# A change to a kernel

A Trainium2 kernel in raw Bass. Each change is traced through the code before it is run; then its result is given, and at the end why.

## The inputs

From the reference program:

~~~python
kernel_name = 'mk_decoder_postln_d1_seqx_r4_22a964'
~~~

The reference program's inputs, by name, type and shape:

~~~text
x: float32 [32, 256, 256]
ctx_1024: float32 [32, 120, 256]
L0_attn_latent_w: float32 [256, 72]
L0_attn_latent_b: float32 [72]
L0_attn_Wd_w: float32 [16, 256, 72]
L0_attn_Wd_b: float32 [16, 72]
L0_attn_out_w: float32 [1152, 256]
L0_attn_out_b: float32 [256]
L0_xattn_Wq: float32 [256, 16, 64]
L0_xattn_Wk: float32 [256, 16, 64]
L0_xattn_Wv: float32 [256, 16, 64]
L0_xattn_Wo: float32 [16, 64, 256]
L0_ffn_gate_w: float32 [16, 256]
L0_ffn_Wg: float32 [16, 512, 256]
L0_ffn_Wu: float32 [16, 512, 256]
L0_ffn_Wd: float32 [16, 256, 512]
L0_ffn_Ws_g: float32 [512, 256]
L0_ffn_Ws_u: float32 [512, 256]
L0_ffn_Ws_d: float32 [256, 512]
~~~

## The kernel

This version passes the check below. Parts that the changes do not touch are left out, as marked.

~~~python
from collections import namedtuple
from contextlib import ExitStack
import numpy as np
import concourse.bass as bass
from concourse import mybir
F32 = mybir.dt.float32
F32R = mybir.dt.float32r
U32 = mybir.dt.uint32
ALU = mybir.AluOpType
ACT = mybir.ActivationFunctionType
AXIS = mybir.AxisListType
P = 128
B, T, C = 32, 256, 256
H, L = 16, 72
S, DH = 120, 64
E, F = 16, 512
CAP = int(T * 2.0 / E)
KC = C // P
TT = T // P
NP = H // 2
SEQS = 4
# ... lines 22 to 30 left out
N_W = 2 * KC * F + F // P * C
# ... lines 32 to 35 left out
CROSS_SCALE = float(DH) ** -0.5
# ... lines 37 to 47 left out
def upto(J, g, per=1, more=0):
    return J * (BODY * per) + (per * (g + 1) + more)
def upto_seq(J, b, per=1, more=0):
    return J * (SEQS * per) + (per * (b + 1) + more)
def upto_pair(J, pr, per=1, more=0):
    return J * (SEQS // 2 * per) + (per * (pr + 1) + more)
def upto_two(J, b, per=1, more=0):
# ... lines 55 to 63 left out
def over_bodies(eng, body, first, end, after, begin=0):
    for J in range(begin, first):
# ... lines 66 to 69 left out
    for J in range(end, after):
# ... lines 71 to 80 left out
class Alloc:
# ... lines 82 to 85 left out
    def sb(self, name, shape, dt=F32):
        return self.ctx.enter_context(self.nc.sbuf_tensor(f"{self.tag}_{name}", shape, dt))
    def split(self, name, shape):
        return self.sb(name + "_hi", shape, F32R), self.sb(name + "_lo", shape, F32R)
    def sem(self, name):
        self.sems.append(self.nc.alloc_semaphore(name=f"{self.tag}_{name}"))
        return self.sems[-1]
# ... lines 93 to 95 left out
def f32(ap):
    return ap.bitcast(F32)
QT = H * L // P
DIRECT = 6
OW_RING = 3
SA_BODY = 32
SA_BODIES = B * NP // SA_BODY
SA_GROUPS = SA_BODY // (2 * NP)
GROUP = 2 * NP
GROUPS = B // 2
def upto_slot(J, g, per=1, more=0):
    return J * (SA_BODY * per) + (per * (g + 1) + more)
def upto_group(J, c, per=1, more=0):
    return J * (SA_GROUPS * per) + (per * (c + 1) + more)
def upto_row(J, c, i, per=1, more=0):
    return J * (2 * SA_GROUPS * per) + (per * (2 * c + i + 1) + more)
def upto_tile(J, t, per=1, more=0):
# ... lines 113 to 125 left out
def moves(piece):
    _, first, end, _ = piece
    return 1 + (end > REST) + (first < REST)
TILE_MOVES = [sum(moves(piece) for piece in pieces(j)) for j in range(QT)]
def moved(J, t):
    later, t = divmod(t, SA_GROUPS * QT)
# ... lines 132 to 137 stand in the diff
        self.shapes = {n: [P, NP, C] if n == "wo" else [P, KC, H * DH] for n in CROSS}
        wo_raw = al.sb("wo_raw", [P, KC * H * DH])
        self.x_raw = al.sb("x_raw", [P, 2, TT, C])
        self.cT_raw = al.sb("cT_raw", [P, KC, 2, S])
        with ExitStack() as lent:
            self.w = {n: tuple(lent.enter_context(al.nc.sbuf_tensor(f"cross_{n}_{part}", self.shapes[n], F32R)) for part in ("hi", "lo"))
                      for n in CROSS}
# ... lines 145 to 156 stand in the diff
    q = al.sb("q", [P, RING, 2, 2, 2, T], F32R)
    kvT = al.sb("kvT", [P, 2, T])
    kvT_a, kvT_b = al.sb("kvT_a", [P, 2, 2, T], F32R), al.sb("kvT_b", [P, 2, 2, T], F32R)
    wd_hi, wd_lo = al.split("wd", [P, KC, H * L])
    lw_hi, lw_lo = al.split("lw", [P, KC, P])
    xT_raw = al.sb("xT_raw", [P, KC, 2, T])
    ow = al.sb("ow", [P, 2, H * C], F32R)
    qbias, lbias, hbias = al.sb("qbias", [P, QT]), al.sb("lbias", [P, 1]), al.sb("hbias", [P, DIRECT])
# ... lines 165 to 170 left out
    with ExitStack() as first:
        first.enter_context(nc.sbuf_tensor("sa_between", [P, (RING + 4) * 2 * 3 * P - 2 * KC * DIRECT * P], F32))
        wh_hi, wh_lo = (first.enter_context(nc.sbuf_tensor(f"sa_wh_{n}", [P, KC, DIRECT * P], F32R)) for n in ("hi", "lo"))
        wd_raw = first.enter_context(nc.sbuf_tensor("sa_wd_raw", [P, KC, H * L], F32))
        lw_raw = first.enter_context(nc.sbuf_tensor("sa_lw_raw", [P, KC, P], F32))
        wh_raw = first.enter_context(nc.sbuf_tensor("sa_wh_raw", [P, KC, DIRECT * P], F32))
        used = KC * (H * L + P + DIRECT * P)
        first.enter_context(nc.sbuf_tensor("sa_below", [P, 4 * RING * T + 2 * TT * C - used], F32))
# ... lines 179 to 189 left out
    Q, SC, TR, PV, O = bank[0], bank[1:3], bank[3:5], bank[5], bank[6:8]
# ... lines 191 to 200 left out
    lw_in, bias_in, w_hi, w_lo, const = al.sem("lw_in"), al.sem("bias_in"), al.sem("w_hi"), al.sem("w_lo"), al.sem("const")
# ... lines 202 to 206 left out
    x1_out, o_mm, o_read = cross.x1_out, cross.o_mm, cross.o_read
    q_in = [al.sem(f"q_in{i}") for i in range(2)]
# ... lines 209 to 214 left out
    q_mm, qhi_done, qlo_done = al.sem("q_mm"), al.sem("qhi_done"), al.sem("qlo_done")
    s_mm, s_read, exp_done = al.sem("s_mm"), al.sem("s_read"), al.sem("exp_done")
# ... lines 217 to 219 left out
    st_done, mv_done, ve_done, rstd_done, x1_done = (
        al.sem("st_done"), al.sem("mv_done"), al.sem("ve_done"), al.sem("rstd_done"), al.sem("x1_done"))
# ... lines 222 to 224 left out
    def wh_part(n):
        return slice(n * 2 * P, (n + 1) * 2 * P)
    KV_MM, KV_TR = 0, 1
    Q_SLOT, Q_SLOT_FIRST = (2, 3, 5, 6, 8, 9, 11, 12, 14), (None, None, None, 6, 8, 10, 12, 13, 14)
    HEAD_SLOT = (1, 2, 7)
    SPLITS = ("lw", None), ("wh", 0), ("wh", 1), ("wd", 1), ("wh", 2), ("wd", 2), ("wd", 3), ("wd", 0)
    SPLIT_SLOT = {2: 0, 3: 2, 4: 3, 5: 6, 6: 8, 7: 9}
    SPLIT_BEFORE = {3: 4, 4: 6, 5: 6, 6: 7, 7: 7, 8: 7, QT: 8}
    X_NEXT, X_SPLIT = 3, (8, 11)
# ... lines 234 to 247 stand in the diff
        def load_wd(n):
            sp.dma_start(wd_raw[:, :, wd_part(n)], d["wd"].rearrange("(k p) n -> p k n", p=P)[:, :, wd_part(n)]).then_inc(wd_in[n], 16)
        def load_xT(J, c):
# ... lines 251 to 262 left out
        sp.sem_inc(q_in[0], 16 * (TILE_MOVES[0] + TILE_MOVES[2]))
        sp.sem_inc(q_in[1], 16 * (TILE_MOVES[1] + sum(moves(piece) for piece in pieces(3) if piece[0] < DIRECT)))
# ... lines 265 to 270 left out
        load_wd(0)
        load_ow(1)
        load_ow(2)
# ... lines 274 to 287 stand in the diff
            c, u = m // GROUP, m % GROUP
            t = tile_at(J, m)
            if t is not None and group_exists(J, c):
                j = t % QT
                need_alone(sp, qlo_done, upto_tile(J, t), spare_sp)
                need(sp, s_mm, upto_slot(J, c * GROUP + 2 * (pieces(j)[-1][0] // 2 - RING) + 1, 2))
                for h, lo, end, row in pieces(j):
# ... lines 295 to 298 left out
                    sp.dma_start(f32(q[lo:end, r, hh]), f32(q_tile[row:row + n, t % 2])).then_inc(landed, 16)
                    if end > REST:
                        at = max(lo, REST)
                        sp.dma_start(f32(q[L + at - REST:L + end - REST, r, hh, 0]),
                                     f32(q_tile[row + at - lo:row + n, t % 2, 0])).then_inc(landed, 16)
                    if lo < REST:
                        to = min(end, REST)
                        sp.dma_start(f32(q[AT + lo:AT + to, r, hh, 1]), f32(q_tile[row:row + to - lo, t % 2, 0])).then_inc(landed, 16)
# ... lines 307 to 313 left out
                        load_ow(p)
            if isinstance(J, int) and J == 0 and m == WO_LOAD:
                sp.dma_start(cross.raw[-1], d["wo"]).then_inc(cross.w_in[-1], 16)
# ... lines 317 to 323 stand in the diff
    def gpsimd(pool):
        pool.memset(mask[:], 0.0).then_inc(const, 1)
        pool.memset(half[:], -0.5).then_inc(const, 1)
        pool.memset(minus_low[:], -1.0).then_inc(const, 1)
        pool.memset(f32(kvT_b[:]), 0.0).then_inc(const, 1)
        pool.wait_ge(const, 4)
        pool.memset(f32(q[64:96, :, :, 1]), 0.0).then_inc(const, 1)
        pool.wait_ge(const, 5)
        pool.affine_select(out=minus_low[:], in_=minus_low[:], compare_op=ALU.is_ge, fill=0.0, base=-L,
                           pattern=[[0, 1]], channel_multiplier=1).then_inc(const, 1)
        pool.affine_select(out=mask[:, 0], in_=mask[:, 0], compare_op=ALU.is_ge, fill=MASKED, base=0,
                           pattern=[[-1, P]], channel_multiplier=1).then_inc(const, 1)
        pool.affine_select(out=mask[:, 2], in_=mask[:, 2], compare_op=ALU.is_ge, fill=MASKED, base=0,
                           pattern=[[-1, P]], channel_multiplier=1).then_inc(const, 1)
        pool.wait_ge(const, 8)
        def split_x(J, c, i):
            need(pool, xhi_done, upto_row(J, c, i))
            pool.tensor_tensor(x_lo[:, c % 2, :, i], xT_raw[:, :, i], f32(x_hi[:, c % 2, :, i]), ALU.subtract).then_inc(xlo_done, 1)
        def slot(J, m):
            for h, r, hh in heads_at(J, m):
                pool.wait_ge(head_hi, h + 1)
                pool.tensor_scalar(q[AT:AT + REST, r, hh, 1], f32(q[0:REST, r, hh, 0]), 1.0, 1.0, ALU.mult, ALU.mult).then_inc(head_dup, 1)
                pool.wait_ge(head_dup, h + 1)
            g = m - IL
            if slot_exists(J, g):
                r = g % RING
                need_alone(pool, inv_done, upto_slot(J, g), spare_pool)
                for hh in range(2):
                    pool.tensor_scalar(prob[:, r, hh, 0:P], prob[:, r, hh, 0:P], inverse[:, r, 2 * hh:2 * hh + 1],
                                       1.0, ALU.mult, ALU.mult)
                    pool.tensor_scalar(prob[:, r, hh, P:3 * P], prob[:, r, hh, P:3 * P],
                                       inverse[:, r, 2 * hh + 1:2 * hh + 2], 1.0, ALU.mult, ALU.mult).then_inc(p_done, 1)
            g = m - PL
            if slot_exists(J, g):
# ... lines 358 to 360 left out
                pool.tensor_scalar(y_lo[AT:AT + REST, r], f32(y_hi[0:REST, r]), 1.0, 1.0, ALU.mult, ALU.mult).then_inc(ydup_done, 1)
                need(pool, ydup_done, upto_slot(J, g))
            c, u = m // GROUP, m % GROUP
            if u == KV_MM and group_exists(J, c):
                need(pool, p_done, upto_slot(J, m - IL, 2))
                need_alone(pool, kvTa_done, upto_group(J, c), spare_pool)
                pool.tensor_scalar(kvT_b[0:L, c], f32(kvT_a[0:L, c]), 1.0, 1.0, ALU.mult, ALU.mult).then_inc(kvTb_done, 1)
                need(pool, kvTb_done, upto_group(J, c, 2, -1))
                pool.tensor_tensor(kvT_b[AT:AT + REST, c], kvT[0:REST], f32(kvT_b[0:REST, c]), ALU.subtract).then_inc(kvTb_done, 1)
# ... lines 370 to 376 stand in the diff
                    pool.tensor_scalar(x1[:, i, t], res[:, i, t], meanvar[:, i, t, 0:1], rstd[:, i, t:t + 1],
                                       ALU.subtract, ALU.mult).then_inc(x1_done, 1)
            for c, i in due(J, m, RES):
                if isinstance(J, int) and J * SA_GROUPS + c == 0 and i == 0:
                    pool.wait_ge(obias_in, 16)
                need(pool, res_in[i], upto_group(J, c, 16))
                for t in range(TT):
                    pool.tensor_tensor(x_res[:, i, t], x_res[:, i, t], obias[:], ALU.add).then_inc(xres_done, 1)
                need(pool, xres_done, upto_row(J, c, i, TT))
            for c, i in due(J, m, RSTD):
                need(pool, ve_done, upto_row(J, c, i))
                pool.tensor_tensor(rstd[:, i], var_eps[:, i], half[:], ALU.pow).then_inc(rstd_done, 1)
        return slot
    def tensor(pe):
        first_use = {KV_MM: (w_lo, 1), HEAD_SLOT[0]: (w_lo, 2), HEAD_SLOT[1]: (w_lo, 3)}
        pe.sem_inc(q_mm, DIRECT // 2)
        def slot(J, m):
            if isinstance(J, int) and J == 0 and m in first_use:
                pe.wait_ge(*first_use[m])
# ... lines 396 to 489 left out
    def scalar(act):
        def split_weight(k):
            name, n = SPLITS[k]
            if name == "lw":
                act.wait_ge(lw_in, 16)
                act.activation(lw_hi[:], lw_raw[:], ACT.Copy).then_inc(w_hi, 1)
            elif name == "wh":
                act.wait_ge(wh_in[n], 16)
                act.activation(wh_hi[:, :, wh_part(n)], wh_raw[:, :, wh_part(n)], ACT.Copy).then_inc(w_hi, 1)
            else:
                act.wait_ge(wd_in[n], 16)
                act.activation(wd_hi[:, :, wd_part(n)], wd_raw[:, :, wd_part(n)], ACT.Copy).then_inc(w_hi, 1)
        def split_ow(p):
            part, raw = ow_pair(p)
            act.wait_ge(ow_in[p % OW_RING], 32 * (p // OW_RING + 1))
            act.activation(part, raw, ACT.Copy).then_inc(owhi_done, 1)
        def split_x(J, c, i):
# ... lines 507 to 521 stand in the diff
        split_x(0, 0, 1)
        split_weight(1)
        split_ow(0)
        act.wait_ge(bias_in, 48)
        def slot(J, m):
            c, u = m // GROUP, m % GROUP
# ... lines 528 to 547 left out
            if slot_exists(J, g):
                r = g % RING
                need(act, pv_mm, upto_slot(J, g))
                if first_body(J) and g == 0:
                    act.wait_ge(w_lo, len(SPLITS))
                need(act, o_mm, upto_slot(J, g - RING))
                act.activation(y_hi[:, r].rearrange("l h t -> l (h t)"), PV[:], ACT.Copy).then_inc(yhi_done, 1)
            g = m - TL
            if slot_exists(J, g):
                r = g % 2
                for hh in range(2):
                    need(act, p_tr, upto_slot(J, g, 2, hh - 1))
# ... lines 560 to 567 stand in the diff
                act.activation(kv_hi[:, c].rearrange("p i t l -> p (i t l)"), kv_bank(J, c)[:], ACT.Copy).then_inc(kvhi_done, 1)
            g = m - SL
            if slot_exists(J, g):
                r = g % RING
                for hh in range(2):
                    for t in range(TT):
                        n = 2 * hh + t
                        need(act, s_read, upto_slot(J, g, 4, n - 3))
                        cols = slice(0, P) if t == 0 else slice(P, 3 * P)
                        act.activation(prob[:, r, hh, cols], prob[:, r, hh, cols], ACT.Exp, bias=shift[:, r, n:n + 1],
                                       scale=-1.0, accum_out=total[:, r, n:n + 1]).then_inc(exp_done, 1)
            if u in X_SPLIT and group_exists(J, c + 1):
                split_x(J, c + 1, X_SPLIT.index(u))
            if first_body(J):
                for k, at in SPLIT_SLOT.items():
                    if m == at:
# ... lines 584 to 591 stand in the diff
            name, n = SPLITS[k]
            hi, lo, raw, cols = {"lw": (lw_hi, lw_lo, lw_raw, slice(None)), "wh": (wh_hi, wh_lo, wh_raw, n is not None and wh_part(n)),
                                 "wd": (wd_hi, wd_lo, wd_raw, n is not None and wd_part(n))}[name]
            dve.wait_ge(w_hi, k + 1)
            dve.tensor_tensor(lo[:, :, cols], raw[:, :, cols], f32(hi[:, :, cols]), ALU.subtract).then_inc(w_lo, 1)
        def split_ow(p):
            part, raw = ow_pair(p)
# ... lines 599 to 610 stand in the diff
        dve.sem_inc(qlo_done, DIRECT // 2)
        split_first_x(0)
        split_weight(0)
        split_first_x(1)
        split_weight(1)
        dve.wait_ge(const, 8)
        split_ow(0)
        def slot(J, m):
# ... lines 619 to 637 left out
            for h, r, hh in heads_at(J, m):
                dve.wait_ge(head_hi, h + 1)
                dve.scalar_tensor_tensor(out=q[0:L, r, hh, 1].rearrange("p i t -> p (i t)"), in0=HEAD[h][0:L], scalar=hbias[0:L, h:h + 1],
                                         in1=f32(q[0:L, r, hh, 0].rearrange("p i t -> p (i t)")),
                                         op0=ALU.add, op1=ALU.subtract).then_inc(head_lo, 1)
            t = tile_at(J, m)
            if t is not None and group_exists(J, c):
                j = t % QT
                need(dve, qhi_done, upto_tile(J, t))
                dve.scalar_tensor_tensor(out=q_tile[:, t % 2, 1].rearrange("p i t -> p (i t)"), in0=Q[:], scalar=qbias[:, j:j + 1],
                                         in1=f32(q_tile[:, t % 2, 0].rearrange("p i t -> p (i t)")),
                                         op0=ALU.add, op1=ALU.subtract).then_inc(qlo_done, 1)
            if u == KV_MM and group_exists(J, c):
                need(dve, kvT_done, upto_group(J, c, 2))
                dve.scalar_tensor_tensor(out=kvT_a[:, c], in0=f32(kvT_a[:, c]), scalar=minus_low[:, 0:1], in1=kvT[:],
                                         op0=ALU.mult, op1=ALU.add).then_inc(kvTa_done, 1)
            g = m - PL
            if slot_exists(J, g):
                r = g % RING
                need(dve, yhi_done, upto_slot(J, g))
                dve.tensor_tensor(y_lo[0:AT, r].rearrange("l h t -> l (h t)"), PV[0:AT, :],
                                  f32(y_hi[0:AT, r].rearrange("l h t -> l (h t)")), ALU.subtract).then_inc(ylo_done, 1)
            g = m - TL
            if slot_exists(J, g):
                r = g % 2
                for hh in range(2):
# ... lines 664 to 677 stand in the diff
                                  x_res[:, i].rearrange("p t c -> p (t c)"), ALU.add).then_inc(o_read, 1)
            for c, i in due(J, m, STATS):
                need(dve, o_read, upto_row(J, c, i))
                for t in range(TT):
                    dve.bn_stats(stats[:, i, t], res[:, i, t]).then_inc(st_done, 1)
                need_alone(dve, st_done, upto_row(J, c, i, TT), spare_dve)
                for t in range(TT):
                    dve.bn_aggr(meanvar[:, i, t], stats[:, i, t]).then_inc(mv_done, 1)
                need(dve, mv_done, upto_row(J, c, i, TT))
                dve.tensor_scalar(var_eps[:, i], meanvar[:, i, :, 1], EPS, None, ALU.add).then_inc(ve_done, 1)
            if first_body(J):
                for k, at in SPLIT_SLOT.items():
                    if m == at:
# ... lines 691 to 698 stand in the diff
            "p_tr": Later(p_tr, 2 * B * NP), "pv_mm": Later(pv_mm, B * NP), "xhi_done": Later(xhi_done, B), "kvhi_done": Later(kvhi_done, GROUPS),
            "qhi_done": Later(qhi_done, QT * GROUPS), "yhi_done": Later(yhi_done, B * NP), "kvTa_done": Later(kvTa_done, GROUPS),
            "kv_done": Later(kv_done, GROUPS), "qlo_done": Later(qlo_done, QT * GROUPS), "ylo_done": Later(ylo_done, B * NP),
            "inv_done": Later(inv_done, B * NP), "st_done": Later(st_done, B * TT), "mv_done": Later(mv_done, B * TT),
            "ve_done": Later(ve_done, B), "rstd_done": Later(rstd_done, B), "xres_done": Later(xres_done, B * TT), "x1_done": Later(x1_done, B * TT)}
    return Engines(sync, gpsimd, tensor, scalar, vector), done
def cross_attention(nc, al, bank, ident, weight_of, token_of, first, cross, d):
    al.sb("cross", [P, len(CROSS) * 2 * KC * H * DH])
# ... lines 707 to 712 left out
    v_hi, v_lo = al.split("v", [S, 2, NP, 3 * DH])
    k_hi, k_lo = al.split("k", [P, 2, NP, 2 * S])
# ... lines 715 to 730 left out
    value, index = al.sb("value", [SEQS * E, CAP]), al.sb("index", [SEQS * E, CAP], U32)
    index_f = al.sb("index_f", [SEQS * E, CAP])
    x_res, res = al.sb("x_res", [P, TT, C]), al.sb("res", [P, TT, C])
    stats, meanvar = al.sb("stats", [P, TT, 6]), al.sb("meanvar", [P, TT, 2])
    var_eps, rstd = al.sb("var_eps", [P, TT]), al.sb("rstd", [P, TT])
    x2 = al.sb("x2", [P, 2, TT, C])
# ... lines 737 to 747 stand in the diff
    x_in, c_in, res_in = cross.x_in, cross.c_in, al.sem("res_in")
    x2_out, x2T_out, o_mm, o_read, col_done = first.x2_out, first.x2T_out, first.o_mm, first.o_read, first.col_done
    chi_done, clo_done = al.sem("chi_done"), al.sem("clo_done")
    x_tr, xThi_done, xTlo_done = al.sem("x_tr"), al.sem("xThi_done"), al.sem("xTlo_done")
    v_mm, vhi_done, vlo_done = al.sem("v_mm"), al.sem("vhi_done"), al.sem("vlo_done")
    k_mm, khi_done, klo_done = al.sem("k_mm"), al.sem("khi_done"), al.sem("klo_done")
    q_mm, qhi_done, qlo_done = al.sem("q_mm"), al.sem("qhi_done"), al.sem("qlo_done")
    s_mm, max_done, exp_done = al.sem("s_mm"), al.sem("max_done"), al.sem("exp_done")
# ... lines 756 to 766 left out
    QL, SL, IL, TL, CL, OL = 2, 4, 5, 6, 8, 10
    NORM, X2T, GATE = 18, 20, 21
    SOFT = (SEQS - 1) * NP + GATE + 1
# ... lines 770 to 776 stand in the diff
    def group_at(J, m, at):
        u = (m - at) // BODY
        return u if (m - at) % BODY == 0 and (not isinstance(J, int) or 0 <= J + u < BODIES) else None
    def bc(ap):
        return ap.rearrange("p (n o) -> p n o", o=1).broadcast_to([P, ap.shape[1], E])
    def sync(sp):
        def slot(J, m):
# ... lines 784 to 787 left out
            if isinstance(J, int) and J == BODIES and m == W1_IN:
                sp.wait_ge(q_mm, B * NP)
                load_expert(sp, first.next_raw[:], first.next_loaded, d, 1)
            if m % NP == 0:
                i = m // NP
                pr = i // 2
                if isinstance(J, int) and J == 0 and i == 0:
                    sp.wait_ge(cross.o_mm, B * NP)
                    sp.dma_start(gate_raw[:], d["gate"].rearrange("(k p) e -> p k e", p=P)).then_inc(gate_in, 16)
                if isinstance(J, int) and J == 0 and i == 2:
                    for k in range(2):
                        sp.wait_ge(cross.x1_out[k], 16 * GROUPS)
# ... lines 800 to 814 left out
                    need_alone(sp, x2Tlo_done, upto_seq(J, i - 3), spare_sp)
                    sp.dma_start(d["x2T"][J * SEQS + (i - 3)], f32(x2T[:].rearrange("p h k t -> p (h k t)"))).then_inc(x2T_out, 16)
        return slot
# ... lines 818 to 831 stand in the diff
        def gather_ahead(e, tiles=range(TILES)):
            for t in tiles:
                pool.indirect_dma_start(first.x_raw[:, e, t], None, d["x2"][0:SEQS * TILES].rearrange("b t c -> (b t) c"),
                                        bass.IndirectOffsetOnAxis(ap=token_of[:, e, t:t + 1], axis=0)).then_inc(first.x_in[e], 16)
        def slot(J, m):
# ... lines 837 to 851 left out
            if isinstance(J, int) and J == BODIES and m in X0_IN:
# ... lines 853 to 858 left out
                gather_ahead(0, (X0_IN.index(m),))
            if isinstance(J, int) and J == BODIES and m == X1_IN:
                gather_ahead(1)
            if isinstance(J, int) and J == BODIES and m == W1_LO:
                for n in range(4):
                    at = slice(n * 512, n * 512 + 512)
                    pool.wait_ge(first.hi_done, 3 + n // 2 + 1)
                    pool.tensor_tensor(first.next_lo[:, at], first.next_raw[:, at], f32(first.next_hi[:, at]),
# ... lines 867 to 877 stand in the diff
                need_alone(pe, score_done, J + (u + 1), spare_pe)
                for t in range(TT):
                    mm = pe.transpose(SCORES_T[:, t * P:t * P + P], score[:, t], ident[:])
# ... lines 881 to 888 left out
            if m % NP in (1, 2) and seq_exists(J, m // NP):
                b, n = m // NP, m % NP - 1
# ... lines 891 to 898 stand in the diff
                    mm = three(pe, v_bank(J, b, n)[0:S, :], cT_hi[:, k, b % 2], cT_lo[:, k, b % 2], w["wv"][0][:, k, half_n],
                               w["wv"][1][:, k, half_n], k == 0, k == KC - 1)
                mm.then_inc(v_mm, 1)
            g = m - SL
            if step_exists(J, g):
                r, b, p = g % RING, (g // NP) % 2, g % NP
                need(pe, qlo_done, upto(J, g))
# ... lines 906 to 912 left out
                mm.then_inc(s_mm, 1)
# ... lines 914 to 927 left out
            if step_exists(J, g):
# ... lines 929 to 932 left out
                Q, K = qk_bank(J, g)[:, 0:T], qk_bank(J, g)[:, T:T + 2 * S]
# ... lines 934 to 1004 left out
    def scalar(act):
        def slot(J, m):
            if m % (2 * NP) == 0 and seq_exists(J, m // NP):
# ... lines 1008 to 1011 left out
                act.activation(cT_hi[:], cT_raw[:], ACT.Copy).then_inc(chi_done, 1)
            if m % NP == 0 and seq_exists(J, m // NP):
                b = m // NP
# ... lines 1015 to 1032 stand in the diff
                for hh in range(2):
                    ins = act.activation(v_hi[:, b % 2, n * NP // 2:(n + 1) * NP // 2, hh * 2 * DH:hh * 2 * DH + DH],
                                         v_bank(J, b, n)[0:S, :].rearrange("s (p h k) -> s p h k", h=2, k=DH)[:, :, hh], ACT.Copy)
                ins.then_inc(vhi_done, 1)
            g = m - QL
            if step_exists(J, g):
# ... lines 1039 to 1041 left out
                act.activation(q_hi[:, r], qk_bank(J, g)[:, 0:T], ACT.Copy).then_inc(qhi_done, 1)
# ... lines 1043 to 1051 left out
            if step_exists(J, g):
# ... lines 1053 to 1055 left out
                act.activation(c_hi[:, r], CX[:, 0:T], ACT.Copy).then_inc(cxhi_done, 1)
            g = m - TL
            if step_exists(J, g):
# ... lines 1059 to 1061 left out
                act.activation(pT_hi[:, r].rearrange("s h t -> s (h t)"), TR[0:S, :], ACT.Copy).then_inc(pThi_done, 1)
# ... lines 1063 to 1087 left out
            if isinstance(J, int) and J == BODIES and m in W0_HI:
# ... lines 1089 to 1091 left out
                act.activation(first.hi[:, at], first.raw[:, at], ACT.Copy).then_inc(first.hi_done, 1)
            if isinstance(J, int) and J == BODIES and m in W1_HI:
                at = WEIGHTS[W1_HI.index(m)]
                if m == W1_HI[0]:
                    act.wait_ge(first.next_loaded, 48)
                    act.wait_ge(s_mm, B * NP)
                act.activation(first.next_hi[:, at], first.next_raw[:, at], ACT.Copy).then_inc(first.hi_done, 1)
        return slot
    def vector(dve):
        def slot(J, m):
            if m % (2 * NP) == 0 and seq_exists(J, m // NP):
                need(dve, chi_done, upto_pair(J, m // (2 * NP)))
                dve.tensor_tensor(cT_lo[:], cT_raw[:], f32(cT_hi[:]), ALU.subtract).then_inc(clo_done, 1)
            if m % NP == 0 and seq_exists(J, m // NP):
                b = m // NP
# ... lines 1107 to 1115 stand in the diff
                b, n = m // NP, m % NP - 1
                if isinstance(J, int) and J == 0 and m == 1:
                    dve.wait_ge(cross.o_mm, B * NP)
                need(dve, vhi_done, upto_seq(J, b, 2, n - 1))
                for hh in range(2):
                    at = (slice(None), b % 2, slice(n * NP // 2, (n + 1) * NP // 2), slice(hh * 2 * DH, hh * 2 * DH + DH))
                    ins = dve.tensor_tensor(v_lo[at], v_bank(J, b, n)[0:S, :].rearrange("s (p h k) -> s p h k", h=2, k=DH)[:, :, hh],
                                            f32(v_hi[at]), ALU.subtract)
                ins.then_inc(vlo_done, 1)
            if m % NP == NORM % NP and seq_exists(J, (m - NORM) // NP):
# ... lines 1126 to 1128 left out
                dve.tensor_tensor(res[:].rearrange("p t c -> p (t c)"), O[:, 0:TT * C],
                                  x_res[:].rearrange("p t c -> p (t c)"), ALU.add).then_inc(o_read, 1)
# ... lines 1131 to 1142 left out
            if step_exists(J, g):
# ... lines 1144 to 1147 left out
                dve.tensor_tensor(q_lo[:, r], qk_bank(J, g)[:, 0:T], f32(q_hi[:, r]), ALU.subtract).then_inc(qlo_done, 1)
# ... lines 1149 to 1293 left out
        for m, part in EXPERTS_AT.get(u, ()):
            ex_part(0, m, part)
    for m in range(XBODY):
        for part in PARTS_OF_CHUNK:
# ... lines 1298 to 1300 left out
class FirstExpert:
    def __init__(self, al):
        with ExitStack() as lent:
            self.raw = lent.enter_context(al.nc.sbuf_tensor("first_w_raw", [P, N_W], F32))
            self.hi, self.lo = (lent.enter_context(al.nc.sbuf_tensor(f"first_w_{n}", [P, N_W], F32R)) for n in ("hi", "lo"))
            self.x_raw = lent.enter_context(al.nc.sbuf_tensor("first_x_raw", [P, 2, TILES, C], F32))
            self.next_raw = lent.enter_context(al.nc.sbuf_tensor("next_w_raw", [P, N_W], F32))
            lent.enter_context(al.nc.sbuf_tensor("first_between", [P, 2 * N_W], F32))
            self.next_hi, self.next_lo = (lent.enter_context(al.nc.sbuf_tensor(f"next_w_{n}", [P, N_W], F32R)) for n in ("hi", "lo"))
# ... lines 1310 to 1314 left out
        self.o_mm, self.o_read, self.col_done = al.sem("ca_o_mm"), al.sem("ca_o_read"), al.sem("col_done")
class ExpertWeights:
    def __init__(self, al, first):
        al.sb("first", [P, 4 * N_W + 2 * TILES * C])
        self.w_raw, self.w_in = [first.raw, first.next_raw], [first.loaded, first.next_loaded]
        self.w_hi, self.w_lo = [first.hi, first.next_hi], [first.lo, first.next_lo]
        self.whi_done, self.wlo_done = al.sem("whi_done"), al.sem("wlo_done")
        shared = [(n, [P, k, KC * F // k]) for n, k in (("sg", KC), ("su", KC), ("sd", FT))]
        raw = [al.sb(n + "_raw", shape) for n, shape in shared]
        hi = [al.sb(n + "_hi", shape, F32R) for n, shape in shared]
        al.sb("next", [P, 2 * N_W])
        lo = [al.sb(n + "_lo", shape, F32R) for n, shape in shared]
# ... lines 1327 to 1329 left out
    for part, name, inner in ((WG, "eg", F), (WU, "eu", F), (WD, "ed", C)):
        sp.dma_start(raw[:, part].rearrange("p (k n) -> p k n", n=inner),
                     d[name][e].rearrange("(k p) n -> p k n", p=P)).then_inc(loaded, 16)
def experts(al, bank, ident, weight_of, token_of, ahead, first, done, d):
    w_raw, w_hi, w_lo, w_in, whi_done, wlo_done = (
# ... lines 1335 to 1361 left out
    const, shared_lo = done["const"], al.sem("shared_lo")
# ... lines 1363 to 1366 left out
    shhi_done, shlo_done, sd_mm, o_read = done["kvhi_done"], done["kv_done"], done["q_mm"], done["qlo_done"]
# ... lines 1368 to 1371 left out
    def starts(J, b, n=0):
        return isinstance(J, int) and 2 * J + b == n
    def n_of(J, n, per=1, more=0):
# ... lines 1375 to 1619 left out
    def scalar(act):
# ... lines 1621 to 1662 left out
        def evict(J, n):
            if exists(J, n):
# ... lines 1665 to 1669 left out
                for t in range(2):
                    j = c * TILES + t
                    ins = act.activation(out[:, i, t], DB[0][:, t * C:t * C + C], ACT.Copy,
                                         scale=weight_of[:, expert_at(J, n), j:j + 1])
# ... lines 1674 to 1795 left out
def program(nc, d):
    with ExitStack() as ctx:
        al = Alloc(nc, ctx, "all")
        bank = [ctx.enter_context(nc.psum_tensor(f"bank{i}", [P, 512], F32)) for i in range(8)]
# ... lines 1800 to 1813 left out
        with ExitStack() as lent:
            cross = CrossAhead(Alloc(nc, lent, "early", whole_program), first)
# ... lines 1816 to 1884 left out
~~~

## The check

Each version is built for the chip and then run in the instruction-level simulator with its race detector on. The run must end, and the outputs must be finite and agree with the reference within bounds. A version can fail by a data race, a semaphore race, a deadlock, NaN or inf, wrong values, a read of memory that it has not written, or a refusal by the build. The simulator fills memory that was never written with NaN and refuses most reads of bytes that still belong to an earlier tile.

## Change 1, to the kernel above

~~~diff
--- before.py
+++ after.py
@@ -132,6 +132,8 @@
     own = [n for k, n in enumerate(TILE_MOVES * SA_GROUPS) if k % 2 == t % 2]
     return J * (16 * sum(own)) + 16 * (later * sum(own) + sum(own[:t // 2 + 1]))
 CROSS = ("wv", "wk", "wq", "wo")
+W_PIECES = 4
+W_COLS = KC * H * DH // W_PIECES
 class CrossAhead:
     def __init__(self, al, first):
         self.spare = first.spare
@@ -145,12 +147,15 @@
             lent.enter_context(al.nc.sbuf_tensor("cross_between", [P, 2 * T], F32))
             self.raw = [lent.enter_context(al.nc.sbuf_tensor(f"cross_{n}_raw", [P, KC * H * DH], F32))[:] for n in CROSS[:-1]] + [wo_raw[:]]
         self.w_in = [al.sem(f"{n}_in") for n in CROSS]
-        self.w_hi, self.w_lo = al.sem("w_hi"), al.sem("w_lo")
+        self.w_hi, self.w_lo, self.wv_lo = al.sem("w_hi"), al.sem("w_lo"), al.sem("wv_lo")
         self.x_in, self.c_in = [al.sem(f"x_in{i}") for i in range(2)], al.sem("c_in")
         self.x1_out = [al.sem(f"x1_out{i}") for i in range(2)]
         self.o_mm, self.o_read = al.sem("sa_o_mm"), al.sem("sa_o_read")
     def flat(self, n):
         return [part[:].rearrange("p k n -> p (k n)") for part in self.w[CROSS[n]]]
+    def piece(self, n, j):
+        at = slice(j * W_COLS, (j + 1) * W_COLS)
+        return [part[:, at] for part in (*self.flat(n), self.raw[n])]
 def self_attention(nc, al, bank, ident, cross, d):
     x_hi, x_lo = al.split("xT", [P, 2, KC, 2, T])
     q_tile = al.sb("q_tile", [P, 2, 2, 2, T], F32R)
@@ -234,14 +239,21 @@
     SL, IL, TL, PL, OL = 6, 7, 8, 10, 12
     LAST = GROUP - 2
     RES_IN, RES = (13, 14), (GROUP + 6, GROUP + 9)
+    X1_LATE = 2 * GROUP + 7
+    READ_LAST = 2 * GROUP - 2
     READ, STATS, RSTD, X1 = (LAST + OL + 1, LAST + OL + 2), (GROUP + 14, 2 * GROUP + 2), (GROUP + 15, 2 * GROUP + 3), (2 * GROUP + 2, 2 * GROUP + 5)
-    CROSS_SPLIT = (6, 7, 8)
+    CROSS_HI = {2: ((0, 0),), 3: ((0, 1),), 4: ((0, 2),), 5: ((0, 3),), 6: ((1, 0), (1, 1), (1, 2)), 7: ((1, 3), (2, 0), (2, 1)),
+                8: ((2, 2), (2, 3))}
+    CROSS_LO_POOL = {3: 0, 4: 1, 5: 2, 6: 3}
+    CROSS_LO = {7: ((1, 0), (1, 1), (1, 2)), 8: ((1, 3), (2, 0), (2, 1)), 9: ((2, 2), (2, 3))}
     OW_LOAD, OW_HI, WO_LOAD = {3: 6, 4: 13, 5: 15, 6: 17, 7: 19}, (None, 10, 12, 14, 16, 18, 20, 22), 2 * GROUP - 4
     def tile_at(J, m):
         slots = Q_SLOT_FIRST if isinstance(J, int) and J == 0 and m < GROUP else Q_SLOT
         return m // GROUP * QT + slots.index(m % GROUP) if m % GROUP in slots else None
     def ow_pair(p):
         return ow[:, :, 2 * p * C:2 * (p + 1) * C], ow_raw[:, p % OW_RING]
+    def x1_at(J, m):
+        return (X1[0], X1_LATE) if isinstance(J, int) and J == SA_BODIES and m < GROUP else X1
     def due(J, m, at):
         return [((m - at[i]) // GROUP, i) for i in range(2) if (m - at[i]) % GROUP == 0 and group_exists(J, (m - at[i]) // GROUP)]
     def sync(sp):
@@ -274,14 +286,14 @@
         sp.dma_start(obias[:], d["obias"]).then_inc(obias_in, 16)
         sp.wait_ge(const, 8)
         def load_cross():
+            sp.wait_ge(q_mm, QT * GROUPS)
+            for n in range(len(CROSS) - 1):
+                sp.dma_start(cross.raw[n].rearrange("p (k n) -> p k n", k=KC),
+                             d[CROSS[n]].rearrange("(k p) n -> p k n", p=P)).then_inc(cross.w_in[n], 16)
             for i in range(2):
                 sp.wait_ge(x1_out[i], 16)
                 sp.dma_start(cross.x_raw[:, i], d["x1"][i].rearrange("(t p) c -> p t c", p=P)).then_inc(cross.x_in[i], 16)
                 sp.dma_start(cross.cT_raw[:, :, i], d["ctxT"][i].rearrange("(k p) s -> p k s", p=P)).then_inc(cross.c_in, 16)
-            sp.wait_ge(q_mm, QT * GROUPS)
-            for n in range(len(CROSS) - 1):
-                sp.dma_start(cross.raw[n].rearrange("p (k n) -> p k n", k=KC),
-                             d[CROSS[n]].rearrange("(k p) n -> p k n", p=P)).then_inc(cross.w_in[n], 16)
         def slot(J, m):
             if isinstance(J, int) and J == SA_BODIES and m == 0:
                 load_cross()
@@ -317,7 +329,7 @@
             for c, i in due(J, m, RES_IN):
                 need(sp, o_read, upto_row(J, c, i - 2))
                 sp.dma_start(x_res[:, i], d["x"][J * (2 * SA_GROUPS) + (2 * c + i)].rearrange("(t p) c -> p t c", p=P)).then_inc(res_in[i], 16)
-            for c, i in due(J, m, X1):
+            for c, i in due(J, m, x1_at(J, m)):
                 need(sp, x1_done, upto_row(J, c, i, TT))
                 sp.dma_start(d["x1"][J * (2 * SA_GROUPS) + (2 * c + i)].rearrange("(t p) c -> p t c", p=P), x1[:, i]).then_inc(x1_out[i], 16)
         return slot
@@ -370,7 +382,11 @@
                 need(pool, kvTb_done, upto_group(J, c, 2))
             if u in X_SPLIT and group_exists(J, c + 1):
                 split_x(J, c + 1, X_SPLIT.index(u))
-            for c, i in due(J, m, X1):
+            if isinstance(J, int) and J == SA_BODIES and m in CROSS_LO_POOL:
+                hi, lo, raw = cross.piece(0, CROSS_LO_POOL[m])
+                pool.wait_ge(cross.w_hi, CROSS_LO_POOL[m] + 1)
+                pool.tensor_tensor(lo, raw, f32(hi), ALU.subtract).then_inc(cross.wv_lo, 1)
+            for c, i in due(J, m, x1_at(J, m)):
                 need(pool, x1_out[i], upto_group(J, c - 1, 16))
                 need_alone(pool, rstd_done, upto_row(J, c, i), spare_pool)
                 for t in range(TT):
@@ -507,15 +523,16 @@
             need(act, xT_in, upto_group(J, c, 32))
             need(act, q_mm, upto_tile(J, (c - 1) * QT - 1))
             act.activation(x_hi[:, c % 2, :, i], xT_raw[:, :, i], ACT.Copy).then_inc(xhi_done, 1)
-        def split_cross(n, k):
-            at = slice(k * H * DH, (k + 1) * H * DH)
-            act.wait_ge(cross.w_in[n], 16)
-            act.wait_ge(q_mm, QT * GROUPS)
-            act.wait_ge(q_in[0], moved(0, GROUPS * QT - 2))
-            act.wait_ge(q_in[1], moved(0, GROUPS * QT - 1))
-            act.wait_ge(s_mm, 2 * B * NP)
-            act.activation(cross.flat(n)[0][:, at], cross.raw[n][:, at], ACT.Copy,
-                           scale=CROSS_SCALE if CROSS[n] == "wq" else 1.0).then_inc(cross.w_hi, 1)
+        def split_cross(m):
+            for n, j in CROSS_HI[m] if m in CROSS_HI else ():
+                hi, lo, raw = cross.piece(n, j)
+                act.wait_ge(cross.w_in[n], 16)
+                act.wait_ge(q_mm, QT * GROUPS)
+                if CROSS[n] != "wv":
+                    act.wait_ge(q_in[0], moved(0, GROUPS * QT - 2))
+                    act.wait_ge(q_in[1], moved(0, GROUPS * QT - 1))
+                    act.wait_ge(s_mm, 2 * B * NP)
+                act.activation(hi, raw, ACT.Copy, scale=CROSS_SCALE if CROSS[n] == "wq" else 1.0).then_inc(cross.w_hi, 1)
         act.sem_inc(qhi_done, DIRECT // 2)
         split_x(0, 0, 0)
         split_weight(0)
@@ -560,8 +577,6 @@
                     if hh == 0:
                         need(act, pv_mm, upto_slot(J, g - 2))
                     act.activation(pT_hi[:, r, hh], TR[hh][:, 0:3 * P], ACT.Copy).then_inc(pThi_done, 1)
-            if isinstance(J, int) and J == SA_BODIES and m in CROSS_SPLIT:
-                split_cross(CROSS_SPLIT.index(m), 0)
             if u == KV_TR and group_exists(J, c):
                 need(act, kv_tr, upto_group(J, c))
                 need(act, pv_mm, upto_slot(J, (c - 1) * GROUP - 1))
@@ -584,8 +599,8 @@
                         split_weight(k)
                 if m in OW_HI:
                     split_ow(OW_HI.index(m))
-            if isinstance(J, int) and J == SA_BODIES and m in CROSS_SPLIT:
-                split_cross(CROSS_SPLIT.index(m), 1)
+            if isinstance(J, int) and J == SA_BODIES:
+                split_cross(m)
         return slot
     def vector(dve):
         def split_weight(k):
@@ -599,12 +614,13 @@
             dve.wait_ge(owhi_done, p + 1)
             dve.scalar_tensor_tensor(out=part, in0=f32(part), scalar=minus_low[:, 0:1], in1=raw,
                                      op0=ALU.mult, op1=ALU.add).then_inc(ow_done, 1)
-        def split_cross(n, k):
-            at = slice(k * H * DH, (k + 1) * H * DH)
-            hi, lo = cross.flat(n)
-            dve.wait_ge(cross.w_hi, KC * n + k + 1)
-            dve.scalar_tensor_tensor(out=lo[:, at], in0=cross.raw[n][:, at], scalar=CROSS_SCALE if CROSS[n] == "wq" else 1.0,
-                                     in1=f32(hi[:, at]), op0=ALU.mult, op1=ALU.subtract).then_inc(cross.w_lo, 1)
+        def split_cross(m):
+            for n, j in CROSS_LO[m] if m in CROSS_LO else ():
+                hi, lo, raw = cross.piece(n, j)
+                dve.wait_ge(s_mm, 2 * B * NP)
+                dve.wait_ge(cross.w_hi, W_PIECES * n + j + 1)
+                dve.scalar_tensor_tensor(out=lo, in0=raw, scalar=CROSS_SCALE if CROSS[n] == "wq" else 1.0,
+                                         in1=f32(hi), op0=ALU.mult, op1=ALU.subtract).then_inc(cross.w_lo, 1)
         def split_first_x(i):
             dve.wait_ge(xhi_done, i + 1)
             dve.tensor_tensor(x_lo[:, 0, :, i], xT_raw[:, :, i], f32(x_hi[:, 0, :, i]), ALU.subtract).then_inc(xlo_done, 1)
@@ -664,14 +680,14 @@
                     need(dve, pThi_done, upto_slot(J, g, 2, hh - 1))
                     dve.tensor_tensor(pT_lo[:, r, hh], TR[hh][:, 0:3 * P], f32(pT_hi[:, r, hh]),
                                       ALU.subtract).then_inc(pTlo_done, 1)
-            if isinstance(J, int) and J == SA_BODIES and m in CROSS_SPLIT:
-                split_cross(CROSS_SPLIT.index(m), 0)
+            if isinstance(J, int) and J == SA_BODIES:
+                split_cross(m)
             if u == KV_TR and group_exists(J, c):
                 need(dve, kvhi_done, upto_group(J, c))
                 dve.tensor_tensor(kv_lo[:, c].rearrange("p i t l -> p (i t l)"), kv_bank(J, c)[:],
                                   f32(kv_hi[:, c].rearrange("p i t l -> p (i t l)")), ALU.subtract).then_inc(kv_done, 1)
             last = isinstance(J, int) and J == SA_BODIES
-            for c, i in due(J, m, (READ[0], READ[0]) if last else READ):
+            for c, i in due(J, m, (READ_LAST, READ_LAST) if last and m < GROUP else READ):
                 need(dve, o_mm, upto_slot(J, c * GROUP + LAST + i))
                 need(dve, xres_done, upto_row(J, c, i, TT))
                 dve.tensor_tensor(res[:, i].rearrange("p t c -> p (t c)"), O[i][:, 0:TT * C],
@@ -691,8 +707,6 @@
                         split_weight(k)
                 if m - 1 in OW_HI:
                     split_ow(OW_HI.index(m - 1))
-            if isinstance(J, int) and J == SA_BODIES and m in CROSS_SPLIT:
-                split_cross(CROSS_SPLIT.index(m), 1)
         return slot
     done = {"const": Later(const, 8), "xT_in": Later(xT_in, 32 * GROUPS), "res_in": [Later(res_in[i], 16 * GROUPS) for i in range(2)],
             "kvT_mm": Later(kvT_mm, GROUPS), "kv_tr": Later(kv_tr, GROUPS), "q_mm": Later(q_mm, QT * GROUPS), "s_mm": Later(s_mm, 2 * B * NP),
@@ -737,11 +751,11 @@
     x2T = al.sb("x2T", [P, 2, KC, T], F32R)
     XT, M, QK, SC, TR, CX, O = *bank[0:3], bank[3:5], *bank[5:8]
     def qk_bank(J, g):
-        return O if isinstance(J, int) and J == 0 and 0 <= g < NP and g % 2 else QK
+        return M if isinstance(J, int) and J == 0 and g in BESIDE else QK
     def qk_before(J, g):
-        return 2 if isinstance(J, int) and J == 0 and g < NP else 1
+        return 2 if isinstance(J, int) and J == 0 and g < NP - 1 else 1
     def v_bank(J, b, n):
-        return CX if isinstance(J, int) and J == 0 and b == 0 and n else M
+        return SC[1] if isinstance(J, int) and J == 0 and b == 0 and n else M
     SCORES_T, VALUE_T, INDEX_T = XT[0:SEQS * E, 0:T], XT[0:CAP, SEQS * E:2 * SEQS * E], XT[0:CAP, 0:SEQS * E]
     GATE_T, LOGITS = M[0:2 * E, 0:T], M[:, T:T + TT * 2 * E]
     const, gate_in, gatehi_done, gate_done = al.sem("const"), al.sem("gate_in"), al.sem("gatehi_done"), al.sem("gate_done")
@@ -770,7 +784,8 @@
     SCORES, ROUNDS = SOFT + NP, CAP // 8
     COLS = SCORES + 2 * NP + 8
     ROUND_AT = (SCORES + 1, SCORES + NP - 1, SCORES + NP, SCORES + NP + 1)
-    WO_SPLIT = 7
+    BESIDE = 1, 3, 5
+    WO_HI, GATE_SPLIT = (7, 9, 11, 13), 15
     W0_HI, X0_IN, W1_IN, W1_HI, W1_LO, X1_IN, W1_DOWN = (4, 5, 6), (0, 1, 2, 3), 2, (7, 8, 9), 6, 5, 12
     WEIGHTS = WG, WU, WD
     first.pool_lo, first.pool_lo_at = first_done, SEQS
@@ -818,14 +833,15 @@
     def gpsimd(pool):
         def first_values():
             pool.wait_ge(cross.o_mm, B * NP)
-            pool.wait_ge(cross.w_lo, KC * (len(CROSS) - 1))
+            pool.wait_ge(cross.w_lo, W_PIECES * 2)
             pool.memset(half[:], -0.5).then_inc(const, 1)
-            zeros = [k_hi[0:DH, :, :, S:2 * S], k_lo[0:DH, :, :, S:2 * S], k_hi[DH:P, :, :, 0:S], k_lo[DH:P, :, :, 0:S],
-                     v_hi[:, :, :, DH:2 * DH], v_lo[:, :, :, DH:2 * DH]]
+            zeros = [t for b in range(2) for t in (
+                k_hi[0:DH, b, :, S:2 * S], k_lo[0:DH, b, :, S:2 * S], k_hi[DH:P, b, :, 0:S], k_lo[DH:P, b, :, 0:S],
+                v_hi[:, b, :, DH:2 * DH], v_lo[:, b, :, DH:2 * DH])]
             for n, t in enumerate(zeros):
                 pool.wait_ge(const, n + 1)
                 pool.memset(f32(t), 0.0).then_inc(const, 1)
-            pool.wait_ge(const, 7)
+            pool.wait_ge(const, 13)
             for q in range(SEQS):
                 pool.iota(first_token[:, q], pattern=[[T * SEQS, BODIES]], base=T * q, channel_multiplier=0,
                           allow_small_or_imprecise_dtypes=True).then_inc(first_done, 1)
@@ -867,11 +883,16 @@
                                        ALU.subtract).then_inc(first.pool_lo, 1)
         return slot
     def tensor(pe):
-        first_use = {1: (cross.w_lo, KC), QL: (cross.w_lo, KC * (len(CROSS) - 1)), SL: (const, 5), QL + 1: (cross.o_read, B), CL: (const, 7),
-                     OL: (cross.w_lo, KC * (len(CROSS) - 1) + 1), GATE: (gate_done, 1)}
+        first_use = {1: ((cross.wv_lo, W_PIECES),), QL: ((cross.w_lo, W_PIECES * 2),), QL + 1: ((vlo_done, 1),), SL: ((const, 5),),
+                     SL + 1: ((vlo_done, 2),), CL: ((const, 7), (cross.o_read, B)), SL + NP: ((const, 11),), CL + NP: ((const, 13),),
+                     GATE: ((gate_done, 1),)}
+        wo_use = {OL + NP // W_PIECES * j: W_PIECES * 2 + j + 1 for j in range(W_PIECES)}
         def slot(J, m):
             if isinstance(J, int) and J == 0 and m in first_use:
-                pe.wait_ge(*first_use[m])
+                for sem, count in first_use[m]:
+                    pe.wait_ge(sem, count)
+            if isinstance(J, int) and J == 0 and m in wo_use:
+                pe.wait_ge(cross.w_lo, wo_use[m])
             u = group_at(J, m, SCORES)
             if u is not None:
                 need(pe, x2Tlo_done, at_most(upto_seq(J, (m - X2T) // NP), B))
@@ -891,8 +912,9 @@
                 need(pe, clo_done, upto_pair(J, b // 2))
                 if v_bank(J, b, n) is M:
                     need(pe, vlo_done, upto_seq(J, b, 2, n - 2))
-                else:
-                    pe.wait_ge(cross.o_read, B - 1)
+                if isinstance(J, int) and J == 0 and b == 1:
+                    pe.wait_ge(qlo_done, BESIDE[-1] + 1)
+                    pe.wait_ge(klo_done, BESIDE[-1] + 1)
                 need(pe, g_done, upto_seq(J, b - 3))
                 for k in range(KC):
                     half_n = slice(n * 512, n * 512 + 512)
@@ -1015,18 +1037,20 @@
                 need(act, x_tr, upto_seq(J, b))
                 need(act, q_mm, upto(J, (b - 1) * NP - 1))
                 if isinstance(J, int) and J == 0 and b == 0:
-                    act.wait_ge(cross.w_lo, KC)
+                    act.wait_ge(cross.wv_lo, W_PIECES)
                 act.activation(xT_hi[:, b % 2].rearrange("p k t -> p (k t)"), XT[:], ACT.Copy).then_inc(xThi_done, 1)
-            if isinstance(J, int) and J == 0 and m == WO_SPLIT:
+            if isinstance(J, int) and J == 0 and m in WO_HI:
+                hi, lo, raw = cross.piece(len(CROSS) - 1, WO_HI.index(m))
                 act.wait_ge(cross.w_in[-1], 16)
-                act.activation(cross.flat(-1)[0], cross.raw[-1], ACT.Copy).then_inc(cross.w_hi, 1)
+                act.activation(hi, raw, ACT.Copy).then_inc(cross.w_hi, 1)
+            if isinstance(J, int) and J == 0 and m == GATE_SPLIT:
                 act.wait_ge(gate_in, 16)
                 act.activation(gate[:, :, 0], gate_raw[:], ACT.Copy).then_inc(gatehi_done, 1)
             if m % NP in (1, 2) and seq_exists(J, m // NP):
                 b, n = m // NP, m % NP - 1
                 if isinstance(J, int) and J == 0 and m == 1:
                     act.wait_ge(cross.o_mm, B * NP)
-                    act.wait_ge(cross.w_lo, KC * (len(CROSS) - 1))
+                    act.wait_ge(cross.w_lo, W_PIECES * 2)
                 need(act, v_mm, upto_seq(J, b, 2, n - 1))
                 if n == 0:
                     need(act, cx_mm, upto(J, (b - 1) * NP - 1))
@@ -1107,9 +1131,12 @@
                 need(dve, xThi_done, upto_seq(J, b))
                 dve.tensor_tensor(xT_lo[:, b % 2].rearrange("p k t -> p (k t)"), XT[:],
                                   f32(xT_hi[:, b % 2].rearrange("p k t -> p (k t)")), ALU.subtract).then_inc(xTlo_done, 1)
-            if isinstance(J, int) and J == 0 and m == WO_SPLIT:
-                dve.wait_ge(cross.w_hi, KC * (len(CROSS) - 1) + 1)
-                dve.tensor_tensor(cross.flat(-1)[1], cross.raw[-1], f32(cross.flat(-1)[0]), ALU.subtract).then_inc(cross.w_lo, 1)
+            if isinstance(J, int) and J == 0 and m - 1 in WO_HI:
+                j = WO_HI.index(m - 1)
+                hi, lo, raw = cross.piece(len(CROSS) - 1, j)
+                dve.wait_ge(cross.w_hi, W_PIECES * 3 + j + 1)
+                dve.tensor_tensor(lo, raw, f32(hi), ALU.subtract).then_inc(cross.w_lo, 1)
+            if isinstance(J, int) and J == 0 and m == GATE_SPLIT + 1:
                 dve.wait_ge(gatehi_done, 1)
                 dve.tensor_tensor(gate[:, :, 1], gate_raw[:], f32(gate[:, :, 0]), ALU.subtract).then_inc(gate_done, 1)
             if m % NP in (1, 2) and seq_exists(J, m // NP):
~~~

### Trace

1. The hunks, in order.
- `W_PIECES = 4`, `W_COLS = 2*16*64/4 = 512`; new semaphore `wv_lo`; `piece(n, j)` returns hi, lo, raw columns.
- New `X1_LATE = 39`, `READ_LAST = 30`, `CROSS_HI`, `CROSS_LO_POOL`, `CROSS_LO`, `x1_at`.
- `load_cross`: weight loads move before the `x1`/`ctxT` loads.
- SP and Pool use `x1_at`; Pool writes `wv` lo on `wv_lo`.
- ScalarE and VectorE `split_cross` work in pieces; `wv` hi loses the `q_in` and `s_mm` waits.
- VectorE final `res` add moves to `READ_LAST`.
- `qk_bank` O becomes M for g in 1, 3, 5; `qk_before`; `v_bank` CX becomes `SC[1]`.
- `WO_HI`, `GATE_SPLIT`; 12 zero memsets, `const` to 13.
- PE `first_use`, `wo_use`; V matmul waits changed.
- `wo` split in four pieces; gate split moves to 15 and 16.

2. Counts. `w_hi`: `wv` pieces give 1-4, `wk` 5-8, `wq` 9-12, `wo` 13-16; the waits `j+1`, `4n+j+1`, `12+j+1` match. `w_lo`: 8 from `CROSS_LO`, then 9-12 at m = 8, 10, 12, 14; `wo_use` is {10:9, 12:10, 14:11, 16:12}. A `wo` piece is 512 columns, two pairs of C = 256, so piece j serves g = 2j at m = 10+2j. `const`: `half` 1, b=0 k zeros 2-5, v zeros 6-7, b=1 k zeros 8-11, v zeros 12-13; the waits 5, 7, 11, 13 agree. Every count closes.

3. Slot moves in the epilogue (J = `SA_BODIES` = 8, GROUP = 16, one group a body since `SA_GROUPS` = 1). `READ` = (27, 28): the old final reads ran at m = 11 with c = -1; now (14-30)/16 = -1, so m = 14. `STATS` for i=0 is 30, also m = 14, printed after the read on the same queue, so `o_read` can be met. `X1` i=1 was 37, so m = 5, c = -2; now 39, m = 7, c = -2. For m ≥ 16 the old tuple holds, m = 21, c = -1. `res[:, 1]` of c = -2 is read by Pool at m = 7 and overwritten by VectorE at m = 14; a wait between them, if any, would be `xres_done` (Pool, `RES` i=1 = 25, m = 9, after m = 7 on that queue), the same chain shape with `x1_done` not awaited in the printed lines. Pool's `need(pool, xres_done…)` follows it. Nothing is skipped or doubled.

4. What lies under `wv` hi and lo, now written earlier? In fp32 words after `CrossAhead`'s 2048+1024+480: the lent block has `wv` hi 0-2048, `wv` lo 2048-4096, `wk` hi 4096-6144, `wk` lo 6144-8192, `wq` 8192-12288, `wo` 12288-16384. Self-attention, assuming it starts at the same base: `x_hi` 2·2·2·256 = 2048 at 0, `x_lo` 2048-4096, `q_tile` 4096-6144, `q` from 6144. So `wv` hi is `x_hi`, `wv` lo is `x_lo`, `wk` hi is `q_tile`, `wk` lo is `q`. The last readers of `x_hi`/`x_lo` are PE matmuls (left out); `act.wait_ge(q_mm, QT * GROUPS)` stays for `wv`, and Pool inherits it through `w_hi`. The dropped `q_in` and `s_mm` waits guard `q_tile` and `q`, which `wv` does not cover. VectorE now waits on `s_mm` itself for `wk` lo. This closes.

5. Does ScalarE block early? At m = 2 it waits on `w_in[0]`, loaded by SP at m = 0 after `q_mm` = 144. The last Q tile is at slot 14 of J = 7, so no epilogue work is needed. At m = 6 `s_mm` = 512 needs g = -1 at m = 5 (SL = 6). VectorE m = 7 needs `w_hi` ≥ 5, ScalarE m = 6. No cycle. The `x1_out[i]` ≥ 16 wait for `x_raw` is unchanged and long met.

6. Pool operand: `pool.tensor_tensor(lo, raw, f32(hi))`, all SBUF, F32R output as in `split_x` writing `x_lo`. Legal; `wv` scale is 1.0.

7. Banks. Cross: XT 0, M 1, QK 2, SC 3-4, TR 5, CX 6, O 7. Self: Q 0, SC 1-2, TR 3-4, PV 5, O 6-7. V for b=0, n=1 now goes to bank 4 at PE m = 2, the old `TR[1]`. Is its last reader done? `pv_mm` and `o_mm` on PE follow `pTlo_done`-type waits (left out), and PE issues them before cross m = 2; the PV matmul needs pT lo, which needs the VectorE read of `TR[1]`. So dropping `o_read, B - 1` is sound: bank 6 is not touched until CL = 8, where `(cross.o_read, B)` now stands; O at m = 10 follows it.

8. Bank M at J = 0. V n=0 writes M at m = 1; Q/K for g = 1 at m = 3 waits `(vlo_done, 1)`. g = 3 and 5 use `qk_before` = 2, so they wait on g = 1 and 3. QK: g = 0, 2, 4, 6 with 2, then g = 7 (`g < 7` false) with 1, waiting on g = 6. g = 8 has 1. V for b = 1 at m = 9 waits `qlo_done` and `klo_done` ≥ 6, that is g = 5; this assumes one `klo_done` increment a step, and the line is left out. `vlo_done` for b=1, n=0 is 2·2-2 = 2, met at m = 2. The gate in M comes at 21, after V of b = 1 and 2. Closed.

9. `SC[1]` reuse: V n=1 read by ScalarE and VectorE at m = 2. `SL + 1` = 5 waits `vlo_done` ≥ 2. Is `SC[1]` first written at m = 4 (g = 0) or m = 5 (g = 1)? The score lines 906-912 are left out; the wait at 5 fits `SC[g % 2]`. This stays undecided on the printed lines.

10. Dictionary keys in `first_use`: 1, 2, 3, 4, 5, 8, 12, 16, 21, all distinct. g = 8 scores at m = 12 and context at m = 16 are the first b = 1 uses. The zero regions are disjoint from the `v_hi`/`k_hi` data columns.

11. Deadlock across phases: cross PE m = 2 and ScalarE m = 1 need `w_lo` ≥ 8, given at self m = 9. `act.wait_ge(cross.wv_lo, 4)` replaces `w_lo, KC`, the same fact (`wv` lo done). `first_values` waits `o_mm` full and `w_lo` 8, but not `wv_lo`; those subtracts are earlier on Pool's own queue, and whether `k`/`v` overlay `raw[0]` depends on left-out allocations. ScalarE has already waited `wv_lo` at m = 0. Gate: `gate_done` at 16 precedes use at 21.

12. `wo` hi pieces at m = 7-13 write 12288-14336, over self-attention buffers, later than or at the old slot 7, after ScalarE's `o_mm` wait at m = 1.

13. Weighing. All counts agree, every removed wait has a replacement, and no printed line gives a certain fault. The open possibilities are races in step 9 (`SC[1]`) and step 11 (Pool memsets against the `raw[0]` reads). The riskiest new access is the early `wv` hi write over `x_hi`, closed by `act.wait_ge(q_mm, QT * GROUPS)`. The version is expected to pass.

Verdict before the run: it passes the check (chance of passing: 66 in 100).

### Result

The version failed with a data race.

~~~text
RaceCondition: Serialization hazard (Pool instruction with Q7 core 6 writing SBUF partitions 96-111 then Pool instruction with Q7 core 0 writing SBUF partitions 96-111): the earlier instruction is Pool instruction #1518 and engine Pool is only synchronized with Pool instructions through #1516 when the current instruction issues; two Q7 cores both reading, or both writing, the same 16 SBUF partitions at the same time can corrupt data and hang the Pool engine (seen on trn2 hardware). Make the Pool engine wait for the earlier instruction's completion before it issues the current one.
Earlier instruction:
I-5389 :  PL TensorScalarPtr out=[dt.float32@sa_x1_set+768:[[1024, 128], [1, 256]]] in=[dt.float32@sa_res_set+768:[[1024, 128], [1, 256]], dt.float32@sa_meanvar_set+6:[[8, 128], [1, 1]], dt.float32@sa_rstd_set+3:[[4, 128], [1, 1]]] op0=AluOpType.subtract reverse0=False op1=AluOpType.mult reverse1=False apply_transpose=False is_tensor_scalar_addr=False is_scalar_tensor_tensor=False is_tensor_tensor_scan=False negate_second_output=False  update:S[sa_x1_done]++1
Current instruction:
I-5393 :  PL TensorScalarPtr out=[dt.float32r@sa_y_lo_set+197632:[[2048, 16], [1, 512]]] in=[dt.float32@sa_y_hi_set+1024:[[2048, 16], [1, 512]], 1, 1] op0=AluOpType.mult reverse0=False op1=AluOpType.mult reverse1=False apply_transpose=False is_tensor_scalar_addr=False is_scalar_tensor_tensor=False is_tensor_tensor_scan=False negate_second_output=False  update:S[sa_ydup_done]++1
~~~

## Trying a fix

The earlier instruction, #1518, is the `x1` scaling at offset 768: i = 1, t = 1, on 128 partitions, where core 6 writes 96-111. The current one is the `y_lo` copy, on 16 partitions starting at 96, so core 0 writes 96-111. Pool is synchronized only through #1516. `X1_LATE` moves this `x1` from m = 5 to m = 7 in the epilogue; the copy follows at m = 8, g = -2. After m = 5, slot 6 still scales `prob`, and likely a left-out wait on `p_done` covers both. At m = 7 and 8, g = m - IL is not negative, so no such work remains, and no `RES` wait falls between. Pool must wait for `x1_done` before the copy. Waiting directly after `x1` keeps its late slot.

~~~diff
--- before.py
+++ after.py
@@ -393,4 +393,6 @@
                     pool.tensor_scalar(x1[:, i, t], res[:, i, t], meanvar[:, i, t, 0:1], rstd[:, i, t:t + 1],
                                        ALU.subtract, ALU.mult).then_inc(x1_done, 1)
+                if isinstance(J, int) and J == SA_BODIES:
+                    need(pool, x1_done, upto_row(J, c, i, TT))
             for c, i in due(J, m, RES):
                 if isinstance(J, int) and J * SA_GROUPS + c == 0 and i == 0:
~~~

With `SA_GROUPS` = 2, c = -2 and i = 1 give a count of 64 - 4 = 60, the same count SP awaits, and Pool has just issued its last increment. The wait therefore ends and completes #1518 before the copy. It adds no dependence on another engine. The `wv_lo` piece at m = 6 is followed by the `xres_done` wait. The remaining risk is a fault hidden later, chiefly the reuse of `SC[1]` or the memsets of the cross phase. Chance of passing: 66 in 100.

The patched version passed the check.

The run confirms that waiting for `x1_done` removes the reported hazard; the patched version was not run on a chip. The wait is a real cure and keeps the later slot, but the condition `J == SA_BODIES` also adds it after `x1` at m = 2, 18 and 21, which the message does not call for. That `p_done` protected the old order remains a guess at left-out lines.

## Why change 1 failed

The Trainium skill, "GPSIMD Engine Reference", states that consecutive Pool instructions are no barrier between the Q7 cores. Since the cores are counted from the operand's start partition, the copy's output, which starts at partition 96, makes core 0 write partitions that core 6 may still be writing for the preceding instruction, even in another tensor; the hazard is real on trn2. Before the change the `prob` block stood between, probably with a wait on its completion in the left-out lines.

The trace in hindsight. Step 3 computed the move, "now 39, m = 7, c = -2", and closed with "Nothing is skipped or doubled." It tested the data hazard on `res[:, 1]` against VectorE, and of what follows the moved block on Pool it named only the `RES` adds at m = 9, not slot 8. It noted "`x1_done` not awaited in the printed lines", which holds for Pool and VectorE but not for SP (`need(sp, x1_done, ...)`), and its order of `x1` before the `RES` adds on Pool answers only for the data in `res[:, 1]`.

The printed lines held a signal: partition-shifting copies on Pool are followed by self-waits (`need(pool, ydup_done, ...)`, `pool.wait_ge(head_dup, h + 1)`), and the one at `KV_MM` also comes after `need(pool, p_done, ...)`. Step 6 checked the new Pool subtract for legal operands, not for its neighbours.

Step 3's `SA_GROUPS` = 1 is false: `SA_BODY // (2 * NP)` is 32 // 16 = 2, so a body has two groups and 32 slots, and step 5's last Q tile is at m = 30 of J = 7. The values of c stand, since `due` divides by `GROUP`. Step 13's "every removed wait has a replacement" is also false: the `q_in` and `s_mm` waits for `wv` were dropped as unneeded, as step 4 itself argued. The races left open in steps 9 and 11 were not reported, and the patched version, which keeps those lines, passed.

To carry over. When a Pool instruction moves to another slot, especially in a draining epilogue where blocks drop out, list its new neighbours on Pool. Where their operands start at different partitions, so that different cores both read, or both write, the same 16 partitions, check for a completion wait between them, even when the tensors differ.
